# A change to a kernel

A Trainium2 kernel in Tile. Each change is traced through the code before it is run; then its result is given, and at the end why.

## The inputs

From the reference program:

~~~python
kernel_name = 'mk_conv_seq_d2_conv_nchw512_f4ee38'
~~~

The reference program's inputs, by name, type and shape:

~~~text
x: float32 [8, 512, 32, 32]
L0_conv_gn_weight: float32 [512]
L0_conv_gn_bias: float32 [512]
L0_conv_w_qkv: float32 [1536, 512]
L0_conv_b_qkv: float32 [1536]
L0_conv_w_proj: float32 [512, 512]
L0_conv_b_proj: float32 [512]
L1_conv_gamma: float32 [512]
L1_conv_beta: float32 [512]
L1_conv_q_w: float32 [512, 512]
L1_conv_q_b: float32 [512]
L1_conv_k_w: float32 [512, 512]
L1_conv_k_b: float32 [512]
L1_conv_v_w: float32 [512, 512]
L1_conv_v_b: float32 [512]
L1_conv_p_w: float32 [512, 512]
L1_conv_p_b: float32 [512]
~~~

## The kernel

This version passes the check below. Parts that the changes do not touch are left out, as marked.

~~~python
from contextlib import ExitStack
import concourse.bass as bass
import concourse.tile as tile
from concourse import mybir
from concourse.bass import ds, ts
from concourse.masks import make_identity
from concourse._compat import with_exitstack
F32 = mybir.dt.float32
I32 = mybir.dt.int32
AF = mybir.ActivationFunctionType
ALU = mybir.AluOpType
AX = mybir.AxisListType
P = 128
EPS = 1e-5
ORDER = (1, 5, 2, 6, 7, 3, 4)
NBIG = 32
RECIPROCALS_MIN, RECIPROCALS_MAX = 1e-20, 1e20
PARAMS = ["gn_w0", "gn_b0", "bq0", "bk0", "bv0", "bp0", "gn_w1", "gn_b1", "bq1", "bk1", "bv1", "bp1"]
@with_exitstack
def two_attention_blocks_kernel(
    ctx: ExitStack,
    tc: tile.TileContext,
    x: bass.AP,
    w: bass.AP,
    params: bass.AP,
    gmat: bass.AP,
    out: bass.AP,
):
    nc = tc.nc
    B, C, T = x.shape
    KC = C // P
    HT = T // 2
    NS = T // P
    const = ctx.enter_context(tc.tile_pool(name="const", bufs=1))
    small = ctx.enter_context(tc.tile_pool(name="small", bufs=3))
    par = const.tile([P, 4 * len(PARAMS)], F32, name="par")
    nc.scalar.dma_start(par, params)
    gm = const.tile([P, 2, P], F32, name="gm")
    nc.scalar.dma_start(gm, gmat.rearrange("l p m -> p l m"))
    ident = const.tile([P, P], F32, name="ident")
    make_identity(nc, ident)
    ones = const.tile([P, P], F32, name="ones")
    nc.vector.memset(ones, 1.0)
    mhalf = const.tile([P, KC], F32, name="mhalf")
    nc.vector.memset(mhalf, -0.5)
    low_recs = const.tile([P, 2, P], F32, name="low_recs")
    nc.vector.memset(low_recs, 1.0)
    all_recs = const.tile([P, 2, P], F32, name="all_recs")
    nc.gpsimd.memset(all_recs, 0.0)
    def matmul(*args, **kw):
        tc.keep_in_program_order(nc.tensor.matmul(*args, **kw))
    def transpose(*args):
        tc.keep_in_program_order(nc.tensor.transpose(*args))
    def pcols(name):
        i = 4 * PARAMS.index(name)
        return par[:, i : i + 4]
    def pcol(name, c):
        return pcols(name)[:, c : c + 1]
    ubias = const.tile([P, KC], F32, name="ubias")
    obias = [const.tile([P, KC], F32, name=f"obias{i}") for i in range(2)]
    dram = ctx.enter_context(tc.tile_pool(name="dram", bufs=1, space=bass.MemoryType.DRAM))
    products = {n: dram.tile([C, C], F32, name=f"product_{n}") for n in "mz"}
    weights = {"q": w[0], "k": w[1], "v": w[2], "p": w[3], **products}
    class GroupNorm:
        def __init__(self, layer, uid, pinned=False):
            self.layer, self.uid, self.pinned = layer, uid, pinned
            self.mv = small.tile([P, KC, 2], F32, tag="mv", name=f"mv_{uid}")
            self.st = [None] * KC
        def half_stats(self, c, half, xh):
            if self.st[c] is None:
                self.st[c] = small.tile([P, 2, 6], F32, tag="bnst", bufs=8, name=f"bnst_{self.uid}_{c}")
            stats = nc.vector.bn_stats(self.st[c][:, half, :], xh)
            if self.pinned:
                tc.keep_in_program_order(stats)
        def end_stats(self, c):
            nc.vector.bn_aggr(self.mv[:, c, :], self.st[c])
        def stats(self, c, xt):
            for i in range(2):
                self.half_stats(c, i, xt[:, ts(i, HT)])
            self.end_stats(c)
        def group_mean(self, ps):
            mean, var = self.mv[:, :, 0], self.mv[:, :, 1]
            matmul(ps, gm[:, self.layer, :], mean, start=True, stop=True)
            self.gmean = small.tile([P, KC], F32, tag="gmean", name=f"gmean_{self.uid}")
            nc.vector.tensor_copy(self.gmean, ps)
            d = small.tile([P, KC], F32, tag="d", name=f"d_{self.uid}")
            nc.vector.tensor_sub(d, mean, self.gmean)
            d2 = small.tile([P, KC], F32, tag="d2", name=f"d2_{self.uid}")
            nc.vector.tensor_mul(d2, d, d)
            self.dv = small.tile([P, KC], F32, tag="dv", name=f"dv_{self.uid}")
            nc.vector.tensor_add(self.dv, d2, var)
        def affine(self, ps):
            matmul(ps, gm[:, self.layer, :], self.dv, start=True, stop=True)
            ve = small.tile([P, KC], F32, tag="ve", name=f"ve_{self.uid}")
            nc.vector.tensor_scalar(ve, ps, EPS, None, ALU.add)
            rstd = small.tile([P, KC], F32, tag="rstd", name=f"rstd_{self.uid}")
            nc.gpsimd.tensor_tensor(rstd, ve, mhalf, ALU.pow)
            self.s = small.tile([P, KC], F32, tag="s", bufs=4, name=f"s_{self.uid}")
            nc.gpsimd.tensor_tensor(self.s, rstd, pcols(f"gn_w{self.layer}"), ALU.mult)
            ms = small.tile([P, KC], F32, tag="ms", name=f"ms_{self.uid}")
            nc.gpsimd.tensor_tensor(ms, self.gmean, self.s, ALU.mult)
            self.b = small.tile([P, KC], F32, tag="b", bufs=4, name=f"b_{self.uid}")
            nc.gpsimd.tensor_tensor(self.b, pcols(f"gn_b{self.layer}"), ms, ALU.subtract)
        def apply(self, engine, dst, src, c):
            s, b = self.s[:, c : c + 1], self.b[:, c : c + 1]
            if engine is nc.scalar:
                tc.keep_in_program_order(nc.scalar.activation(dst, src, AF.Identity, bias=b, scale=s))
            else:
                engine.tensor_scalar(dst, src, s, b, ALU.mult, ALU.add)
    def left_sums(lo, hi, s124, add, sub):
        n = len(lo)
        s1, s2, s4 = ([f(j) for j in range(n)] for f in s124)
        a11, a21, a12, a22 = [l[0] for l in lo], [l[1] for l in lo], [h[0] for h in hi], [h[1] for h in hi]
        steps = [lambda j=j: add(s1[j], a21[j], a22[j]) for j in range(n)]
        steps += [lambda j=j: sub(s2[j], s1[j], a11[j]) for j in range(n)]
        steps += [lambda j=j: sub(a21[j], a11[j], a21[j]) for j in range(n)]
        steps += [lambda j=j: sub(s4[j], a12[j], s2[j]) for j in range(n)]
        return {1: a11, 2: a12, 3: s4, 4: a22, 5: s1, 6: s2, 7: a21}, steps
    def right_sums(lo, hi, t124, sub):
        n = len(lo)
        t1, t2, t4 = ([f(j) for j in range(n)] for f in t124)
        b11, b12, b21, b22 = [l[0] for l in lo], [l[1] for l in lo], [h[0] for h in hi], [h[1] for h in hi]
        steps = [lambda j=j: sub(t1[j], b12[j], b11[j]) for j in range(n)]
        steps += [lambda j=j: sub(t2[j], b22[j], t1[j]) for j in range(n)]
        steps += [lambda j=j: sub(b12[j], b22[j], b12[j]) for j in range(n)]
        steps += [lambda j=j: sub(t4[j], b21[j], t2[j]) for j in range(n)]
        return {1: b11, 2: b21, 3: b22, 4: t4, 5: t1, 6: t2, 7: b12}, steps
    def main_path(ctx):
        big = ctx.enter_context(tc.tile_pool(name="big", bufs=NBIG))
        wpool = ctx.enter_context(tc.tile_pool(name="wpool", bufs=3))
        upool = ctx.enter_context(tc.tile_pool(name="upool", bufs=1))
        rpool = ctx.enter_context(tc.tile_pool(name="rpool", bufs=2))
        rowpool = ctx.enter_context(tc.tile_pool(name="rows", bufs=3, space=bass.MemoryType.DRAM))
        spool = ctx.enter_context(tc.tile_pool(name="spill", bufs=2, space=bass.MemoryType.DRAM))
        ps_acc = ctx.enter_context(tc.tile_pool(name="ps_acc", bufs=2, space=bass.MemoryType.PSUM))
        def big_tile(name, shape=(P, T)):
            return big.tile(list(shape), F32, tag="big", name=name)
        def pair_tile(name):
            return big_tile(name, (P, 2, HT))
        def acc_tile(name):
            return ps_acc.tile([P, HT], F32, tag="acc", name=name)
        ps_pools = []
        ps_stack = ctx.enter_context(ExitStack())
        def psum_pools(stage, bufs):
            finish()
            ps_stack.close()
            ps_pools[:] = [
                ps_stack.enter_context(
                    tc.tile_pool(name=f"ps_{stage}_{n}", bufs=bufs, space=bass.MemoryType.PSUM)
                ) for n in "abc"
            ]
        def load_x(b, c, what):
            t = big_tile(f"{what}_{b}_{c}")
            nc.sync.dma_start(t, x[b, c * P : (c + 1) * P, :])
            return t
        background = []
        def run_background(n):
            for _ in range(min(n, len(background))):
                background.pop(0)()
        tail = []
        def finish():
            while tail:
                tail.pop(0)()
        def wino(uid, mm, done, middle=(6, 2, 5, 7), hooks=(), after=(), back=2):
# ... lines 165 to 167 left out
            def u_tile(what, i):
                return upool.tile([P, HT], F32, tag=f"{what}{i}", bufs=2 if what == "t" else 1, name=f"{what}{i}_{uid}")
            def upper(t, i, what):
                t[i] = u_tile(what, i)
                nc.vector.tensor_add(t[i], ps["b", i], t1[i])
            def step(p):
                n = bank[p]
                for i in range(2):
                    start = (n, i) not in ps
                    if start:
                        ps[n, i] = ps_pools["abc".index(n)].tile([P, HT], F32, tag="ps", name=f"ps{n}{i}_{uid}")
# ... lines 179 to 182 left out
                    elif p == 2:
                        done(i, 0, 0, ps["a", i], None)
                    elif p == 6:
                        upper(u2, i, "u")
# ... lines 187 to 191 left out
                    elif p == 3:
                        done(i, 0, 1, ps["c", i], u2[i])
                run_background(back)
                for f in hooks.pop(0) if hooks else ():
                    f()
            step(1)
            finish()
            for p in middle:
                step(p)
            tail.extend([lambda: step(4), lambda: step(3), *after])
        wdram = {n: dram.tile([P, 7, 2, C // 2], F32, name=f"sums_{n}") for n in weights}
        def weight_factors(t):
            return {p: t[:, ORDER.index(p), :, :] for p in range(1, 8)}
        def prepare(n):
            t = wpool.tile([P, 7, 2, C // 2], F32, tag="w", name=f"prepare_{n}")
            half = lambda kh, mh: weights[n][ts(kh, C // 2), ts(mh, C // 2)].rearrange("(k p) m -> p k m", p=P)
            f = weight_factors(t)
            for p, kh, mh in ((1, 0, 0), (7, 0, 1), (4, 1, 1), (2, 1, 0)):
                nc.sync.dma_start(f[p], half(kh, mh))
            _, steps = left_sums(
                [(f[1], f[7])], [(f[2], f[4])], (lambda j: f[5], lambda j: f[6], lambda j: f[3]),
                lambda *a: tc.keep_in_program_order(nc.vector.tensor_add(*a)),
                lambda *a: tc.keep_in_program_order(nc.vector.tensor_sub(*a)),
            )
            return t, steps
        def keep(n, t):
            nc.sync.dma_start(wdram[n], t)
        wdram2 = {n: dram.tile([P, 7, 7, P], F32, name=f"sums2_{n}") for n in "qkmv"}
        def keep2(n, t, engine=nc.gpsimd):
            if engine is nc.gpsimd:
                u = wpool.tile([P, 4, 7, P], F32, tag="w", name=f"prepare2_{n}")
                u = [u[:, i, :, :] for i in range(4)]
            else:
                u = [big_tile(f"prepare2_{n}_{i}", (P, 7, P)) for i in range(4)]
            quarter = lambda k, i: t[:, :, k, ts(i, P)]
            a11, a21, a12, a22 = quarter(0, 0), quarter(0, 1), quarter(1, 0), quarter(1, 1)
            s1, s2, s3, s4 = u
            for dst, x, y, op in (
                (s1, a21, a22, ALU.add), (s2, s1, a11, ALU.subtract), (s3, a11, a21, ALU.subtract),
                (s4, a12, s2, ALU.subtract),
            ):
                tc.keep_in_program_order(engine.tensor_tensor(dst, x, y, op))
            for j, f in enumerate((a11, a12, s4, a22, s1, s2, s3)):
                nc.sync.dma_start(wdram2[n][:, :, j, :], f)
        twice = {n: [(n, 0), (n, 1)] for n in wdram2}
        layer0 = [*twice["v"], *twice["k"], *twice["q"]]
        uses = ["p", *layer0] if B > 1 else ["p"]
        for b in range(1, B):
            uses += ["p", *twice["m"], "z"] + (layer0 if b + 1 < B else [])
        uses += [*twice["m"], "z"]
        loaded = []
        def load_weight():
            if uses:
                n = uses.pop(0)
                t = wpool.tile([P, 7 * C], F32, tag="w", name=f"w_{n[0]}_{len(uses)}")
                if isinstance(n, tuple):
                    t = t.rearrange("p (i j m) -> p i j m", i=4, j=7)
                    i = n[1]
                    t = t[:, : 4 - i]
                    nc.sync.dma_start(t, wdram2[n[0]][:, 4 * i : 4 + 3 * i])
                else:
                    t = t.rearrange("p (i k m) -> p i k m", i=7, k=2)
                    nc.sync.dma_start(t, wdram[n])
                loaded.append((n, t))
        def weight_part(n):
            name, t = loaded.pop(0)
            assert name == n
            return t
        def weight(n):
            return weight_factors(weight_part(n))
        def image_factors(h, uid, sub=nc.vector.tensor_sub):
            tiles = [pair_tile(f"t{i}_{uid}") for i in (1, 2, 4)]
            halves = lambda t: (t[:, :HT], t[:, HT:])
            return right_sums(
                [halves(t) for t in h[:2]], [halves(t) for t in h[2:]],
                [lambda j, t=t: t[:, j, :] for t in tiles], sub,
            )
        def by_channel(wf, hf, uid, done, **kw):
            def mm(p, i, ps, start):
                for k in range(2):
                    matmul(ps, wf[p][:, k, ts(i, P)], hf[p][k], start=start and k == 0, stop=k == 1, skip_group_check=True)
            wino(uid, mm, done, **kw)
        def by_token(wf, hf, name, **kw):
            out = [big_tile(f"{name}_{j}", (P, 2, C)) for j in range(NS // 2)]
            def mm(p, i, ps, start):
                for jj in range(2):
                    for k in range(2):
                        matmul(
                            ps[:, ts(jj, C // 2)], hf[p][k][:, ts(2 * i + jj, P)], wf[p][:, k, :],
                            start=start and (jj, k) == (0, 0), stop=(jj, k) == (1, 1), skip_group_check=True,
                        )
            def done(i, r, c, ps, u):
                dst = out[2 * c + i][:, :, ts(r, C // 2)]
                src = ps.rearrange("p (a b) -> p a b", a=2)
                if u is None:
                    nc.scalar.copy(dst, src)
                else:
                    nc.vector.tensor_add(dst, src, u.rearrange("p (a b) -> p a b", a=2))
            wino(name, mm, done, **kw)
            return out
        def biased(out, bias):
            def done(i, r, c, ps, u):
                oc = 2 * r + i
                dst = out[oc][:, ts(c, HT)]
                if u is None:
                    nc.scalar.activation(dst, ps, AF.Identity, bias=bias[:, oc : oc + 1])
                else:
                    nc.vector.scalar_tensor_tensor(dst, ps, bias[:, oc : oc + 1], u, ALU.add, ALU.add)
            return done
        def channel_tiles(name):
            return [big_tile(f"{name}_{c}") for c in range(KC)]
        def conv(wf, hf, bias, name, **kw):
            out = channel_tiles(name)
            by_channel(wf, hf, name, biased(out, bias), **kw)
            return out
        def inner_factors(hf, uid, pin=lambda ins: ins):
            f, steps = {}, []
            for p in ORDER:
                t = big_tile(f"inner{p}_{uid}", (P, 4, 2 * P))
                t1, t2, t3, t4 = (t[:, i, :] for i in range(4))
                b11, b12, b21, b22 = (hf[p][k][:, ts(i, 2 * P)] for k in range(2) for i in range(2))
                f[p] = {1: b11, 2: b21, 3: b22, 4: t4, 5: t1, 6: t2, 7: t3}
                def make(ops=((t1, b12, b11), (t2, b22, t1), (t3, b22, b12), (t4, b21, t2))):
                    for dst, x, y in ops:
                        pin(nc.gpsimd.tensor_tensor(dst, x, y, ALU.subtract))
                steps.append(make)
            return f, steps
        def query_factors(f, uid):
            t = big_tile(f"inner_{uid}", (P, 4, 2 * P))
            s1, s2, s3, s4 = (t[:, i, :] for i in range(4))
            a11, a21, a12, a22 = (f[k][:, ts(i, 2 * P)] for k in range(2) for i in range(2))
            for dst, x, y, op in (
                (s1, a21, a22, ALU.add), (s2, s1, a11, ALU.subtract), (s3, a11, a21, ALU.subtract),
                (s4, a12, s2, ALU.subtract),
            ):
                tc.keep_in_program_order(nc.gpsimd.tensor_tensor(dst, x, y, op))
            return {1: a11, 2: a12, 3: s4, 4: a22, 5: s1, 6: s2, 7: s3}
        def inner_steps(uid, parity, k, mm, add, y, x, extra, after7, final, early=()):
            ps, tmp = {}, {}
            def bank(n):
                ps[n] = ps_pools["abc".index(n)].tile([P, 2, 2 * P], F32, tag="ps", name=f"ps{n}_{uid}")[:, :k, :]
            def keep_tmp(what, tag):
                tmp[what] = upool.tile([P, 2, 2 * P], F32, tag=f"{tag}{parity}", name=f"{what}_{uid}")[:, :k, :]
                return tmp[what]
            def put(dst, n, at):
                if x is None:
                    (d,) = dst
                    nc.scalar.copy(d, ps[n])
                else:
                    add(dst, ps[n], x(*at))
# ... lines 342 to 382 left out
            tail.extend(final)
        def conv2(n, f, bias, name, hooks=(), after=(), by_tokens=False):
            out = channel_tiles(name)
            hooks = list(hooks)
            def blocks(places, r, cc):
                if len(places) == 2 and places[0][0] == places[1][0] and places[0][1] < places[1][1]:
                    t = out[2 * places[0][0] + r].rearrange("p (c q n) -> p c q n", c=2, q=2)
                    return [t[:, :, cc, :]]
                return [
                    out[2 * i + r].rearrange("p (c q n) -> p c q n", c=2, q=2)[:, c : c + 1, cc, :] for i, c in places
                ]
            def add(dst, ps, x):
                n = max(len(dst), len(x))
                for i in range(n):
                    d = dst[i] if len(dst) == n else dst[0][:, i : i + 1, :]
                    psi = ps[:, i : i + 1, :] if n > 1 else ps
                    xi = x[i] if len(x) == n else x[0][:, i : i + 1, :]
                    if isinstance(d, tuple):
                        d, oc = d
                        nc.vector.scalar_tensor_tensor(d, psi, bias[:, oc : oc + 1], xi, ALU.add, ALU.add)
                    else:
                        nc.vector.tensor_add(d, psi, xi)
            def more(dst, x, y, r, cc):
                (d,), (x,), (y,) = (blocks([at], r, cc) for at in (dst, x, y))
                nc.gpsimd.tensor_tensor(d, x, y, ALU.add)
            def biased_half(i, c):
                if bias is not None:
                    for r in range(2):
                        oc = 2 * i + r
                        t = out[oc][:, ts(c, HT)]
                        tc.keep_in_program_order(nc.scalar.activation(t, t, AF.Identity, bias=bias[:, oc : oc + 1]))
            def pair(s, products, y, x, final):
                def written(r, cc):
                    to = blocks(y, r, cc)
                    if s < 3 or bias is None:
                        return to
                    return [(t, 2 * i + r) for t, (i, _) in zip(to, y)]
                w = weights2[s // 2][:, (0, 2, 0, 1)[s] :]
                def mm(ps, j, start):
                    for i, p in enumerate(products):
                        wt = w[:, i, j - 1, :]
                        if not by_tokens:
                            matmul(ps[:, i, :], wt, f[p][j], start=start and i == 0, stop=True, skip_group_check=True)
                            continue
                        for h in range(2):
                            matmul(
                                ps[:, i, ts(h, P)], f[p][j][:, ts(h, P)], wt,
                                start=start and (i, h) == (0, 0), stop=True, skip_group_check=True,
                            )
                def extra(r, cc, read, done):
                    if products == (7,):
                        if read:
                            more((0, 1), (0, 1), (1, 1), r, cc)
                        if done:
                            more((1, 1), (1, 0), (1, 1), r, cc)
# ... lines 438 to 448 left out
        def reciprocals(total, uid, across, queue=nc.sync):
            sums = acc_tile(f"sums_{uid}")[:, : 2 * P].rearrange("p (a b) -> p a b", a=2)
            for i in range(4):
                matmul(sums[ts(i, 32), :, :], ones[:, :32], total[:, :, ts(i, P)], start=True, stop=True)
            rc = rpool.tile([P, 2, P], F32, tag="rc", name=f"rc_{uid}")
            nc.vector.reciprocal(rc, sums)
            nc.vector.tensor_tensor(low_recs, low_recs, rc, ALU.min)
            nc.gpsimd.tensor_tensor(all_recs, all_recs, rc, ALU.add)
            rows = rowpool.tile([2, 4, P], F32, tag="rows", name=f"rows_{uid}")
            queue.dma_start(rows.rearrange("j i n -> i j n"), rc[0:P:32, :, :])
            if across:
                r = pair_tile(f"r_{uid}")
                for j in range(2):
                    row = rows[j : j + 1].rearrange("j i n -> j (i n)")
                    queue.dma_start(r[:, j, :], row.to_broadcast([P, HT]))
            else:
                r = rpool.tile([P, HT], F32, tag="r", name=f"r_{uid}")
                for j in range(2):
                    row = rows[j : j + 1].rearrange("j i n -> j (i n)")
                    queue.dma_start(r[ts(j, 64), :], row.to_broadcast([64, HT]))
            return r
        def attention0(b, q, k, v, a, extra):
            n = 0
            for hp in range(KC):
                for tb in (0, 1) if hp < KC - 1 else (1, 0):
# ... lines 474 to 476 left out
                    for s in range(NS):
                        sc = ps_pools[(0, 2, 1)[n % 3]].tile([P, 2, HT], F32, tag="sc", name=f"sc_{uid}_{s}")
# ... lines 479 to 494 left out
                    for s in range(NS):
                        for j in range(2):
# ... lines 497 to 499 left out
                            )
                    for f in extra.pop(0) if extra else ():
                        f()
                    dst = a[hp][:, ts(tb, HT)]
                    nc.scalar.copy(dst, av)
                    last = (hp, tb) == (KC - 1, 0)
                    r = reciprocals(total, uid, False, nc.scalar if last else nc.sync)
                    if not last:
                        nc.gpsimd.tensor_tensor(dst, dst, r, ALU.mult)
                    else:
                        scaled = lambda dst=dst, r=r: tc.keep_in_program_order(nc.vector.tensor_mul(dst, dst, r))
            assert not extra
            return scaled
        def scores1(f, gf, gsteps, first, uid, stats):
            scale = C**-0.5
            e = {(c, cc, r): pair_tile(f"e_{uid}_{c}{cc}{r}") for r in range(2) for c in range(2) for cc in range(2)}
            total = pair_tile(f"sum_{uid}")
            parts = [pair_tile(f"sum{r}_{uid}") for r in range(2)]
            g2 = {1: first}
            def factors(p):
                g2[p] = query_factors(gf[p], f"{p}_{uid}")
            def blocks(at, r, cc):
                return [e[at[1], cc, at[0]][:, :, ts(r, 2 * P)]]
            def add(dst, ps, x):
                nc.vector.tensor_add(dst[0], ps, x[0])
            def more(dst, x, y, r, cc):
                tc.keep_in_program_order(
                    nc.gpsimd.tensor_tensor(blocks(dst, r, cc)[0], blocks(x, r, cc)[0], blocks(y, r, cc)[0], ALU.add)
                )
            def exps(r, c):
                for cc in (1, 0):
                    nc.scalar.activation(e[c, cc, r], e[c, cc, r], AF.Exp, scale=scale)
            def add_up(r, c):
                on = lambda dst, x, y: lambda: tc.keep_in_program_order(nc.gpsimd.tensor_tensor(dst, x, y, ALU.add))
                if r == c:
                    return [on(parts[r], e[c, 0, r], e[c, 1, r])]
                return [
                    *(on(parts[r], parts[r], e[c, cc, r]) for cc in range(2)),
                    on(total[:, r, :], parts[r][:, 0, :], parts[r][:, 1, :]),
                ]
            def product(s, p, y, x, before, small, after7=(), final=()):
                def mm(ps, j, start):
                    for i in range(2):
                        matmul(
                            ps[:, i, :], f[p][j][:, ts(i, P)], g2[p][j], start=start and i == 0, stop=True, skip_group_check=True
                        )
                def extra(r, cc, read, written):
                    if p == 6 and written:
                        more((0, 1), (1, 0), (1, 1), r, cc)
                    if p == 7 and written:
                        more((1, 1), (1, 0), (1, 1), r, cc)
                inner_steps(
                    f"{uid}_{s}", s % 2, 2, mm, add, lambda *at: blocks(y, *at), x and (lambda *at: blocks(x, *at)),
                    extra, after7, final, [lambda: background.extend(small), *(lambda q=q: factors(q) for q in before)],
                )
            product(0, 1, (1, 0), None, [2], stats[:3] + gsteps[:2])
            product(1, 2, (0, 0), (1, 0), [5], gsteps[2:4], (), [lambda: exps(0, 0)])
            product(2, 5, (1, 1), None, [6, 4], gsteps[4:] + stats[3:5])
            product(3, 6, (1, 0), (1, 0), [7, 3], [])
            product(4, 7, (1, 0), (1, 0), [], stats[5:7])
            product(5, 3, (0, 1), (0, 1), [], stats[7:10] + add_up(0, 0), [lambda: exps(1, 1)], [lambda: exps(0, 1)])
            product(
                6, 4, (1, 0), (1, 0), [], stats[10:] + add_up(1, 1) + add_up(0, 1), (),
                [lambda: exps(1, 0), lambda: background.extend(add_up(1, 0) + steps)],
            )
            t = [[pair_tile(f"t{n}_{uid}_{cc}") for cc in range(2)] for n in (1, 2, 4)]
            engines = [nc.vector] * 4 + [nc.gpsimd] * 4
            fs, steps = right_sums(
                [(e[0, cc, 0], e[0, cc, 1]) for cc in range(2)], [(e[1, cc, 0], e[1, cc, 1]) for cc in range(2)],
                [lambda cc, n=n: t[n][cc] for n in range(3)],
                lambda *a: engines.pop(0).tensor_tensor(*a, ALU.subtract),
            )
            return total, {p: [x[:, i, :] for x in fs[p] for i in range(2)] for p in fs}
        def values1(b, zf, ef, r, xt, uid, hooks):
            def mm(p, i, ps, start):
                for k in range(4):
                    matmul(
                        ps, zf[p][k // 2][:, k % 2, ts(i, P)], ef[p][k], start=start and k == 0, stop=k == 3, skip_group_check=True
                    )
            def done(i, row, c, ps, u):
                oc = 2 * row + i
                o = upool.tile([P, HT], F32, tag="o", bufs=2, name=f"o_{uid}_{oc}_{c}")
                if u is None:
                    nc.vector.tensor_mul(o, ps, r[:, c, :])
                else:
                    nc.vector.tensor_add(o, ps, u)
                    nc.vector.tensor_mul(o, o, r[:, c, :])
                xh = xt[oc][:, ts(c, HT)]
                nc.vector.scalar_tensor_tensor(xh, o, obias[1][:, oc : oc + 1], xh, ALU.add, ALU.add)
                nc.sync.dma_start(out[b, oc * P : (oc + 1) * P, ts(c, HT)], xh)
            wino(f"av_{uid}", mm, done, middle=(2, 5, 6, 7), hooks=hooks, back=4)
        def raw(n, i):
            ts_ = [pair_tile(f"raw{n}_{h}") for h in range(2)]
            for kc in range(KC):
                nc.sync.dma_start(ts_[kc // 2][:, kc % 2, :], w[i, ts(kc, P), :])
            return [ts_[kc // 2][:, kc % 2, :] for kc in range(KC)]
        def ps_tile(n, name):
            return acc_tile(name) if n == "acc" else ps_pools["abc".index(n)].tile([P, HT], F32, tag="ps", name=name)
        def spread(f, n):
            for i in range(n):
                f(i, nc.scalar.copy if i % 2 else nc.vector.tensor_copy)
        def natural(wt, nm, banks):
            ts_ = [pair_tile(f"nat{nm}_{h}") for h in range(2)]
            t = [ts_[o // 2][:, o % 2, :] for o in range(KC)]
            pt = [ps_tile(banks[o // 2], f"tr_w{nm}_{o}") for o in range(KC)]
            for kc in range(KC):
                for o in range(KC):
                    transpose(pt[o][:, ts(kc, P)], wt[kc][:, ts(o, P)], ident)
            spread(lambda o, copy: tc.keep_in_program_order(copy(t[o], pt[o])), KC)
            return t
        def product(lhs, rhs, nm, hooks=()):
            hooks = dict(hooks)
            ts_ = [pair_tile(f"prod{nm}_{h}") for h in range(2)]
            for ic in range(KC):
                ps = ps_tile("a", f"ps_w{nm}_{ic}")
                for kc in range(KC):
                    matmul(ps, lhs[kc][:, ts(ic, P)], rhs[kc], start=(kc == 0), stop=(kc == KC - 1))
                    if ic * KC + kc in hooks:
                        hooks[ic * KC + kc]()
                nc.scalar.copy(ts_[ic // 2][:, ic % 2, :], ps)
                if ic % 2:
                    nc.sync.dma_start(
                        products[nm][ts(ic // 2, C // 2), :].rearrange("(kc p) o -> p kc o", p=P), ts_[ic // 2]
                    )
        def bias_products(lhs):
            n = len(lhs)
            ps = acc_tile("ps_bias")
            for kc in range(KC):
                for i, (m, vec) in enumerate(lhs):
                    matmul(ps[32 * i : 32 * i + 1, :], pcol(vec, kc), m[kc], start=(kc == 0), stop=(kc == KC - 1))
            row = big_tile("bias_rows")
            rows = dram.tile([n, C], F32, name="bias_rows_dram")
            for i in range(n):
                nc.vector.tensor_copy(row[32 * i : 32 * i + 1, :C], ps[32 * i : 32 * i + 1, :])
            nc.sync.dma_start(rows, row[0 : 32 * n : 32, :C])
            cols = const.tile([P, n, KC], F32, name="bias_cols")
            for i in range(n):
                nc.sync.dma_start(cols[:, i, :], rows[i].rearrange("(c p) -> p c", p=P))
            return [cols[:, i, :] for i in range(n)]
        def prologue():
            raw_k = raw("k", 5)
            raw_q = raw("q", 4)
            h0 = [load_x(0, c, "h0") for c in range(KC)]
            first = {n: prepare(n) for n in "vqk"}
            wk = natural(raw_k, "k", ("a", "b"))
            wq = natural(raw_q, "q", ("c", "acc"))
            norm = GroupNorm(0, "0_0", pinned=True)
            for c in range(KC):
                norm.stats(c, h0[c])
            hf, steps = image_factors(h0, "h0_0")
            def normed():
                norm.affine(acc_tile("gvar_0_0")[:, :KC])
                for c in range(KC):
                    norm.apply(nc.scalar if c % 2 else nc.gpsimd, h0[c], h0[c], c)
            product(
                wq, wk, "m", {6: lambda: norm.group_mean(acc_tile("gmean_0_0")[:, :KC]), 9: normed},
            )
            raw_v = raw("v", 6)
            raw_p = raw("p", 7)
            for f in first["v"][1]:
                f()
            background.extend(steps)
            for n in "qk":
                background.extend(first[n][1])
            v = by_token(weight_factors(first["v"][0]), hf, "v0_0", middle=(2, 5, 6, 7), back=4)
            finish()
            run_background(len(background))
            keep2("v", first["v"][0], nc.vector)
            x1 = [load_x(1, c, "x1") for c in range(KC)] if B > 1 else []
            norm1 = GroupNorm(0, "0_1")
            background.extend(lambda c=c: norm1.stats(c, x1[c]) for c in range(len(x1)))
            q = conv(weight_factors(first["q"][0]), hf, pcols("bq0"), "q0_0")
            keep2("q", first["q"][0])
            keep2("k", first["k"][0])
            t, steps = prepare("m")
            k = conv(weight_factors(first["k"][0]), hf, pcols("bk0"), "k0_0", hooks=[[], [], [], [], steps])
            finish()
            keep2("m", t)
            raw_p0 = raw("p0", 3)
            wv = natural(raw_v, "v", "bc")
            norm1.group_mean(acc_tile("gmean_0_1")[:, :KC])
            product(wv, raw_p, "z")
            norm1.affine(acc_tile("gvar_0_1")[:, :KC])
            bias = bias_products([(wk, "bq1"), (raw_p, "bv1"), (raw_p0, "bv0")])
            later = []
            for n in "pz":
                t, steps = prepare(n)
                later.append(steps)
                later.append([lambda n=n, t=t: keep(n, t), load_weight])
            later.append([
                lambda: tc.keep_in_program_order(nc.vector.tensor_copy(ubias, bias[0])),
                lambda: tc.keep_in_program_order(nc.vector.tensor_add(obias[1], bias[1], pcols("bp1"))),
                lambda: tc.keep_in_program_order(nc.vector.tensor_add(obias[0], bias[2], pcols("bp0"))),
                load_weight,
            ])
            return lambda s, head: v[s // 2][:, s % 2, ts(head, 64)], q, k, norm1, later
        psum_pools("first", 2)
        v, q, k, norm0, later = prologue()
        spills = {}
        def load_again(b, c, what):
            t = big_tile(f"{what}_{b}_{c}")
            nc.sync.dma_start(t, spills[b][c])
            return t
        def all_background():
            run_background(len(background))
        def begun(load, norm, b, what):
            t = [None] * KC
            def start(c):
                t[c] = load(b, c, what)
            return (
                t, [lambda c=c: start(c) for c in range(KC)],
                [lambda c=c: norm.apply(nc.scalar, t[c], t[c], c) for c in range(KC)],
            )
        def factors_ahead(h, loads, applies, uid):
            made, hooks = {}, [[] for _ in range(5)]
            def begin():
                for f in loads:
                    f()
                hf, t = image_factors(h, uid)
                made["inner"], inner = inner_factors(hf, uid)
                hooks[1] += applies[:1]
                hooks[2] += [applies[1], inner[0], *t[:2]]
                hooks[3] += [*applies[2:], inner[1], *t[2:4]]
                hooks[4] += [*inner[2:4], lambda: background.extend([*t[4:6], *inner[4:6], *t[6:], inner[6]])]
            hooks[0].append(begin)
            return hooks, made
        def projection(b, af, xt, hooks=()):
            norm = GroupNorm(1, f"1_{b}", pinned=b > 0)
            stats, rest = [], []
            def residual(i, r, c, ps, u):
                oc = 2 * r + i
                xh = xt[oc][:, ts(c, HT)]
                tc.keep_in_program_order(
                    nc.vector.scalar_tensor_tensor(xh, ps, obias[0][:, oc : oc + 1], xh, ALU.add, ALU.add)
                )
                if (r, c) == (1, 1):
                    rest.append(lambda: tc.keep_in_program_order(nc.vector.tensor_add(xh, xh, u)))
                elif u is not None:
                    nc.vector.tensor_add(xh, xh, u)
                stats.append(lambda: norm.half_stats(oc, c, xh))
                if c == 1 - r:
                    stats.append(lambda: norm.end_stats(oc))
            def add_rest():
                for f in rest:
                    f()
            def store():
                spills[b] = spool.tile([KC, P, T], F32, tag="spill", name=f"spill_{b}")
                for c in range(KC):
                    nc.sync.dma_start(spills[b][c], xt[c])
            by_channel(
                weight("p"), af, f"p_{b}", residual, middle=(5, 6, 7, 2), hooks=[[], [], hooks, [], [add_rest]],
                after=[load_weight, store],
            )
            return norm, stats
        def norm_hooks(norm, uid):
            return [
                [], [all_background], [lambda: norm.group_mean(acc_tile(f"gmean_{uid}")[:, :KC])],
                [lambda: norm.affine(acc_tile(f"gvar_{uid}")[:, :KC])],
            ]
        def values(b, f, hooks=()):
            norm = None
            if b + 1 < B:
                norm = GroupNorm(0, f"0_{b + 1}")
                for c in range(KC):
                    background.append(lambda c=c: norm.stats(c, load_x(b + 1, c, "ahead")))
            v = conv2("v", f, None, f"v0_{b}", hooks, by_tokens=True)
            return lambda s, head: v[head // 2][:, s * P + head % 2 * 64 : s * P + head % 2 * 64 + 64], norm
        def keys_and_queries(b, f, norm, hooks):
            mean, affine = [], []
            if norm:
                mean.append(lambda: norm.group_mean(acc_tile(f"gmean_0_{b + 1}")[:, :KC]))
                affine.append(lambda: norm.affine(acc_tile(f"gvar_0_{b + 1}")[:, :KC]))
            if hooks:
                k = conv2("k", f, None, f"k0_{b}", hooks)
                q = conv2("q", f, pcols("bq0"), f"q0_{b}", [[all_background], mean, affine])
            else:
                k = conv2("k", f, None, f"k0_{b}", [[all_background, *mean], [], [], affine])
                q = conv2("q", f, pcols("bq0"), f"q0_{b}")
            return q, k
        def layer1_scores(b, inner):
            g = conv2("m", inner, ubias, f"g1_{b}")
            stiles = [pair_tile(f"sg{i}_{b}") for i in (1, 2, 4)]
            halves = lambda t: (t[:, :HT], t[:, HT:])
            gf, gsteps = left_sums(
                [halves(t) for t in g[:2]], [halves(t) for t in g[2:]],
                [lambda j, t=t: t[:, j, :] for t in stiles], nc.vector.tensor_add, nc.vector.tensor_sub,
            )
            return gf, gsteps
        def layer1_rest(b, inner, gf, gsteps, stats, hooks, ahead):
            first = query_factors(gf[1], f"1_1_{b}")
            total, ef = scores1(inner, gf, gsteps, first, f"1_{b}", stats)
            state = {}
            def sums():
                state["r"] = reciprocals(total, f"1_{b}", True)
            z = by_token(
                weight("z"), hf, f"z1_{b}", hooks=[*hooks, [sums]], back=3,
                after=[load_weight, lambda: background.extend(zsteps)],
            )
            all_background()
            xt = [load_again(b, c, "x") for c in range(KC)]
            stiles = [big_tile(f"sz{i}_{b}", (P, 2, 2, C // 2)) for i in (1, 2, 4)]
            halves = lambda t: (t[:, :, : C // 2], t[:, :, C // 2 :])
            zf, zsteps = left_sums(
                [halves(t) for t in z[:2]], [halves(t) for t in z[2:]],
                [lambda j, t=t: t[:, j, :, :] for t in stiles], nc.vector.tensor_add, nc.vector.tensor_sub,
            )
            values1(b, zf, ef, state["r"], xt, f"1_{b}", ahead)
        for b in range(B):
            extra = [[] for _ in range(2 * 2 * KC)]
            for i, fs in enumerate(later):
                extra[i] += fs
            later = []
            h, loads, applies = [], [], []
            if b > 0:
                h, loads, applies = begun(load_again, norm1, b - 1, "h1")
            elif B > 1:
                h, loads, applies = begun(load_x, norm0, 1, "h0")
            for f in loads:
                f()
            for i, f in enumerate(applies):
                extra[2 * i + 1].append(f)
            a = channel_tiles(f"a0_{b}")
            here = lambda *t: tc.keep_in_program_order(nc.vector.tensor_sub(*t))
            af, steps = image_factors(a, f"a_{b}", here)
            if b > 0:
                hf, t = image_factors(h, f"h1_{b - 1}", here)
                for i, fs in enumerate((t[:1], t[1:2], (t[2], t[4]), (t[6], t[3]), (t[5], t[7]), steps[:2], steps[2:4])):
                    extra[2 * i + 3] += fs
            elif B > 1:
                hf, t = image_factors(h, "h0_1", here)
                for i, fs in enumerate((t[:2], (t[2], t[4]), (t[6], t[3]), (t[5], t[7], *steps[:2]), steps[2:4])):
                    extra[2 * i + 7] += fs
            psum_pools(f"attention_{b}", 1)
            scaled = attention0(b, q, k, v, a, extra)
# ... lines 834 to 837 left out
            xt = [load_x(b, c, "x") for c in range(KC)]
            if B > 1:
                inner, sums2 = inner_factors(hf, f"h1_{b - 1}" if b > 0 else "h0_1", tc.keep_in_program_order)
                for f in sums2:
                    f()
                norm1, stats = projection(b, af, xt, [scaled, steps[7]])
            if b > 0:
                gf, gsteps = layer1_scores(b - 1, inner)
                _, _, mean, affine = norm_hooks(norm1, f"1_{b}")
                if b + 1 < B:
                    h, loads, applies = begun(load_x, norm0, b + 1, "h0")
                    ahead, made = factors_ahead(h, loads, applies, f"h0_{b + 1}")
                else:
                    h, loads, applies = begun(load_again, norm1, b, "h1")
                    ahead = [loads, *([f] for f in applies)]
                layer1_rest(b - 1, inner, gf, gsteps, stats, [[], mean, [], affine], ahead)
                if b + 1 < B:
                    v, norm0 = values(b + 1, made["inner"])
                    q, k = keys_and_queries(b + 1, made["inner"], norm0, ())
            elif B > 1:
                v, norm0 = values(1, inner)
                hooks = norm_hooks(norm1, "1_0")
                hooks[0].append(lambda: background.extend(stats))
                q, k = keys_and_queries(1, inner, norm0, hooks)
            else:
                for f in (*steps[:7], scaled, steps[7]):
                    f()
                all_background()
                norm1, stats = projection(0, af, xt)
                finish()
                background.extend(stats)
                for f in sum(norm_hooks(norm1, "1_0"), []):
                    f()
                h, loads, applies = begun(load_again, norm1, 0, "h1")
                for f in loads + applies:
                    f()
        hf, steps = image_factors(h, f"h1_{B - 1}")
        inner, sums2 = inner_factors(hf, f"h1_{B - 1}")
        for f in steps + sums2:
            f()
        gf, gsteps = layer1_scores(B - 1, inner)
        layer1_rest(B - 1, inner, gf, gsteps, [], [[]] * 4, ())
        finish()
        good = small.tile([P, 2], F32, tag="good", name="good")
        for i, (t, op, limit, within) in enumerate(
            ((low_recs, ALU.min, RECIPROCALS_MIN, ALU.is_ge), (all_recs, ALU.add, RECIPROCALS_MAX, ALU.is_le))
        ):
            extreme = small.tile([P, 1], F32, tag="extreme", name=f"extreme{i}")
            nc.vector.tensor_reduce(extreme, t, AX.XY, op)
            nc.vector.tensor_scalar(good[:, i : i + 1], extreme, limit, None, within)
        both = small.tile([P, 1], F32, tag="both", name="both")
        nc.vector.tensor_mul(both, good[:, 0:1], good[:, 1:2])
        ps = acc_tile("ps_good")
        matmul(ps[0:1, 0:1], both, ones[:, 0:1], start=True, stop=True)
        nc.vector.tensor_scalar(flag, ps[0:1, 0:1], -1.0, float(P), ALU.mult, ALU.add)
    def general_path(b, ctx):
        imgs = ctx.enter_context(tc.tile_pool(name="gimg", bufs=1))
        qkpool = ctx.enter_context(tc.tile_pool(name="gqka", bufs=1))
        work = ctx.enter_context(tc.tile_pool(name="gwork", bufs=2))
        ps_sc = ctx.enter_context(tc.tile_pool(name="gps_sc", bufs=2, space=bass.MemoryType.PSUM))
        ps_acc = ctx.enter_context(tc.tile_pool(name="gps_acc", bufs=2, space=bass.MemoryType.PSUM))
        wpool = ctx.enter_context(tc.tile_pool(name="gw", bufs=2))
        def weight(n):
            t = wpool.tile([P, KC, C], F32, tag="w", name=f"g_w_{n}")
            nc.sync.dma_start(t, weights[n].rearrange("(kc p) o -> p kc o", p=P))
            return t
        def acc_tile(name):
            return ps_acc.tile([P, HT], F32, tag="acc", name=name)
        def normed(layer, xt):
            norm = GroupNorm(layer, f"general_{layer}")
            for c in range(KC):
                norm.stats(c, xt[c])
            norm.group_mean(acc_tile(f"g_gmean_{layer}")[:, :KC])
            norm.affine(acc_tile(f"g_gvar_{layer}")[:, :KC])
            h = [imgs.tile([P, T], F32, tag=f"h{c}", name=f"g_h{layer}_{c}") for c in range(KC)]
            for c in range(KC):
                norm.apply(nc.vector, h[c], xt[c], c)
            return h
        def by_channel(wt, h, biases, name):
            t = [qkpool.tile([P, T], F32, tag=f"{name}{oc}", name=f"g_{name}_{oc}") for oc in range(KC)]
            for oc in range(KC):
                for th in range(2):
                    ps = acc_tile(f"g_ps_{name}_{oc}_{th}")
                    for kc in range(KC):
                        nc.tensor.matmul(
                            ps, wt[:, kc, ts(oc, P)], h[kc][:, ts(th, HT)], start=(kc == 0), stop=(kc == KC - 1)
                        )
                    nc.vector.tensor_scalar(t[oc][:, ts(th, HT)], ps, biases[:, oc : oc + 1], None, ALU.add)
            return t
        def by_token(wt, h, name):
            t = qkpool.tile([P, NS, C], F32, tag="v", name=f"g_{name}")
            for s in range(NS):
                ps = acc_tile(f"g_ps_{name}_{s}")
                for kc in range(KC):
                    nc.tensor.matmul(ps, h[kc][:, ts(s, P)], wt[:, kc, :], start=(kc == 0), stop=(kc == KC - 1))
                nc.vector.tensor_copy(t[:, s, :], ps)
            return t
        def softmax_transposed(score, scale, uid):
            sc = ps_sc.tile([P, T], F32, tag="sc", name=f"g_sc_{uid}")
            for sh in range(2):
                score(sc[:, ts(sh, HT)], sh)
            top = work.tile([P, 1], F32, tag="top", name=f"g_top_{uid}")
            nc.vector.tensor_reduce(top, sc, AX.X, ALU.max)
            ntop = work.tile([P, 1], F32, tag="ntop", name=f"g_ntop_{uid}")
            nc.vector.tensor_scalar(ntop, top, -scale, None, ALU.mult)
            e = work.tile([P, T], F32, tag="e", name=f"g_e_{uid}")
            rsum = work.tile([P, 1], F32, tag="rsum", name=f"g_rsum_{uid}")
            nc.scalar.activation(e, sc, AF.Exp, bias=ntop, scale=scale, accum_out=rsum)
            rinv = work.tile([P, 1], F32, tag="rinv", name=f"g_rinv_{uid}")
            nc.vector.reciprocal(rinv, rsum)
            nc.vector.tensor_scalar(e, e, rinv, None, ALU.mult)
            eT = work.tile([P, NS, P], F32, tag="eT", name=f"g_eT_{uid}")
# ... lines 950 to 955 left out
        xt = [imgs.tile([P, T], F32, tag=f"x{c}", name=f"g_x_{c}") for c in range(KC)]
# ... lines 957 to 962 left out
        a = [qkpool.tile([P, T], F32, tag=f"a{c}", name=f"g_a_{c}") for c in range(KC)]
# ... lines 964 to 968 left out
                    def score(dst, sh, rows=rows):
                        nc.tensor.matmul(dst, q[hp][rows, ts(t, P)], k[hp][rows, ts(sh, HT)], start=True, stop=True)
# ... lines 971 to 991 left out
            def score(dst, sh):
                for kc in range(KC):
                    nc.tensor.matmul(
                        dst, g[kc][:, ts(t, P)], h[kc][:, ts(sh, HT)], start=(kc == 0), stop=(kc == KC - 1)
                    )
# ... lines 997 to 1007 left out
    flag = const.tile([1, 1], I32, name="flag")
# ... lines 1009 to 1014 left out
def kernel(**inputs):
# ... lines 1016 to 1019 left out
    B, C, H, W = x.shape
    NH, KC = 8, C // P
# ... lines 1022 to 1042 left out
    args = [nc.dram_tensor(n, a.shape, mybir.dt.from_np(a.dtype), kind="ExternalInput").ap() for n, a in arrays.items()]
    args.append(nc.dram_tensor("out", (B, C, H * W), F32, kind="ExternalOutput").ap())
# ... lines 1045 to 1049 left out
~~~

## The check

Each version is built for the chip and then run in the instruction-level simulator with its race detector on. The run must end, and the outputs must be finite and agree with the reference within bounds. A version can fail by a data race, a semaphore race, a deadlock, NaN or inf, wrong values, a read of memory that it has not written, or a refusal by the build. The simulator fills memory that was never written with NaN and refuses most reads of bytes that still belong to an earlier tile. Tile gives a tile its slot at its first write; tiles of one tag take their slots in the order in which the code first writes them, while other ready work may be reordered; a deadlock over slots is found when the kernel is built.

## Change 1, to the kernel above

~~~diff
--- before.py
+++ after.py
@@ -13,7 +13,7 @@
 P = 128
 EPS = 1e-5
 ORDER = (1, 5, 2, 6, 7, 3, 4)
-NBIG = 32
+NBIG = 33
 RECIPROCALS_MIN, RECIPROCALS_MAX = 1e-20, 1e20
 PARAMS = ["gn_w0", "gn_b0", "bq0", "bk0", "bv0", "bp0", "gn_w1", "gn_b1", "bq1", "bk1", "bv1", "bp1"]
 @with_exitstack
@@ -216,7 +216,7 @@
             return t, steps
         def keep(n, t):
             nc.sync.dma_start(wdram[n], t)
-        wdram2 = {n: dram.tile([P, 7, 7, P], F32, name=f"sums2_{n}") for n in "qkmv"}
+        wdram2 = {n: dram.tile([P, 7, 7, P], F32, name=f"sums2_{n}") for n in "qkmvz"}
         def keep2(n, t, engine=nc.gpsimd):
             if engine is nc.gpsimd:
                 u = wpool.tile([P, 4, 7, P], F32, tag="w", name=f"prepare2_{n}")
@@ -237,8 +237,8 @@
         layer0 = [*twice["v"], *twice["k"], *twice["q"]]
         uses = ["p", *layer0] if B > 1 else ["p"]
         for b in range(1, B):
-            uses += ["p", *twice["m"], "z"] + (layer0 if b + 1 < B else [])
-        uses += [*twice["m"], "z"]
+            uses += ["p", *twice["m"], *twice["z"]] + (layer0 if b + 1 < B else [])
+        uses += [*twice["m"], *twice["z"]]
         loaded = []
         def load_weight():
             if uses:
@@ -560,7 +560,7 @@
             product(5, 3, (0, 1), (0, 1), [], stats[7:10] + add_up(0, 0), [lambda: exps(1, 1)], [lambda: exps(0, 1)])
             product(
                 6, 4, (1, 0), (1, 0), [], stats[10:] + add_up(1, 1) + add_up(0, 1), (),
-                [lambda: exps(1, 0), lambda: background.extend(add_up(1, 0) + steps)],
+                [lambda: exps(1, 0), lambda: background.extend(add_up(1, 0) + steps[:4])],
             )
             t = [[pair_tile(f"t{n}_{uid}_{cc}") for cc in range(2)] for n in (1, 2, 4)]
             engines = [nc.vector] * 4 + [nc.gpsimd] * 4
@@ -569,12 +569,12 @@
                 [lambda cc, n=n: t[n][cc] for n in range(3)],
                 lambda *a: engines.pop(0).tensor_tensor(*a, ALU.subtract),
             )
-            return total, {p: [x[:, i, :] for x in fs[p] for i in range(2)] for p in fs}
+            return total, {p: [x[:, i, :] for x in fs[p] for i in range(2)] for p in fs}, steps[4:]
         def values1(b, zf, ef, r, xt, uid, hooks):
             def mm(p, i, ps, start):
                 for k in range(4):
                     matmul(
-                        ps, zf[p][k // 2][:, k % 2, ts(i, P)], ef[p][k], start=start and k == 0, stop=k == 3, skip_group_check=True
+                        ps, zf[p][i][:, ts(k, P)], ef[p][k], start=start and k == 0, stop=k == 3, skip_group_check=True
                     )
             def done(i, row, c, ps, u):
                 oc = 2 * row + i
@@ -682,10 +682,10 @@
             norm1.affine(acc_tile("gvar_0_1")[:, :KC])
             bias = bias_products([(wk, "bq1"), (raw_p, "bv1"), (raw_p0, "bv0")])
             later = []
-            for n in "pz":
+            for n, store in ("p", keep), ("z", keep2):
                 t, steps = prepare(n)
                 later.append(steps)
-                later.append([lambda n=n, t=t: keep(n, t), load_weight])
+                later.append([lambda n=n, t=t, store=store: store(n, t), load_weight])
             later.append([
                 lambda: tc.keep_in_program_order(nc.vector.tensor_copy(ubias, bias[0])),
                 lambda: tc.keep_in_program_order(nc.vector.tensor_add(obias[1], bias[1], pcols("bp1"))),
@@ -787,21 +787,21 @@
             return gf, gsteps
         def layer1_rest(b, inner, gf, gsteps, stats, hooks, ahead):
             first = query_factors(gf[1], f"1_1_{b}")
-            total, ef = scores1(inner, gf, gsteps, first, f"1_{b}", stats)
+            total, ef, esteps = scores1(inner, gf, gsteps, first, f"1_{b}", stats)
             state = {}
             def sums():
                 state["r"] = reciprocals(total, f"1_{b}", True)
-            z = by_token(
-                weight("z"), hf, f"z1_{b}", hooks=[*hooks, [sums]], back=3,
-                after=[load_weight, lambda: background.extend(zsteps)],
+            z = conv2(
+                "z", inner, None, f"z1_{b}", [*hooks[:2], [*hooks[2], sums], hooks[3]],
+                after=[lambda: background.extend(zsteps + esteps)], by_tokens=True,
             )
             all_background()
             xt = [load_again(b, c, "x") for c in range(KC)]
-            stiles = [big_tile(f"sz{i}_{b}", (P, 2, 2, C // 2)) for i in (1, 2, 4)]
-            halves = lambda t: (t[:, :, : C // 2], t[:, :, C // 2 :])
+            stiles = [pair_tile(f"sz{i}_{b}") for i in (1, 2, 4)]
+            halves = lambda i, h: (z[i][:, ts(h, HT)], z[2 + i][:, ts(h, HT)])
             zf, zsteps = left_sums(
-                [halves(t) for t in z[:2]], [halves(t) for t in z[2:]],
-                [lambda j, t=t: t[:, j, :, :] for t in stiles], nc.vector.tensor_add, nc.vector.tensor_sub,
+                [halves(i, 0) for i in range(2)], [halves(i, 1) for i in range(2)],
+                [lambda j, t=t: t[:, j, :] for t in stiles], nc.vector.tensor_add, nc.vector.tensor_sub,
             )
             values1(b, zf, ef, state["r"], xt, f"1_{b}", ahead)
         for b in range(B):
@@ -850,7 +850,7 @@
                 else:
                     h, loads, applies = begun(load_again, norm1, b, "h1")
                     ahead = [loads, *([f] for f in applies)]
-                layer1_rest(b - 1, inner, gf, gsteps, stats, [[], mean, [], affine], ahead)
+                layer1_rest(b - 1, inner, gf, gsteps, stats, [mean, affine, [], []], ahead)
                 if b + 1 < B:
                     v, norm0 = values(b + 1, made["inner"])
                     q, k = keys_and_queries(b + 1, made["inner"], norm0, ())
~~~

### Trace

1. Hunks in diff order.
- `NBIG`: 32 to 33, SBUF tag "big", one more 4 KiB slot.
- `wdram2` gains a DRAM tile "sums2_z"; `uses` holds `("z",0)`, `("z",1)` in place of "z".
- `scores1`: queues `steps[:4]`, returns `steps[4:]`.
- `values1`: the stationary operand becomes `zf[p][i][:, ts(k, P)]`.
- Prologue: z is stored by `keep2`, which takes a "w" tile and runs on gpsimd.
- `layer1_rest`: z comes from `conv2(..., by_tokens=True)` on `inner`; `sums` sits in hook 2; `after` queues `zsteps + esteps`; `sz` tiles become `pair_tile`.
- Main loop: hooks become `[mean, affine, [], []]`.

2. Is the z layout right? The existing by-token caller reads `v[head // 2][:, s * P + head % 2 * 64 ...]`, so tile oc holds channel block oc, with token block s at columns 128s. `blocks` agrees: `out[2*i+r]` picks the channel block, `(c q n)` the token half and quarter, and `ts(h, P)` the block inside the quarter. In the new code `halves(i, h)` is `(z[i][:, ts(h, HT)], z[2 + i][:, ts(h, HT)])`. So a11[i] is channel block i with token blocks 0-3, a21 is channel blocks 2-3, and a12 is token blocks 4-7. Then `zf[p][i][:, ts(k, P)]` has 128 token partitions of block k and 128 channels, k=0..3, against `ef[p][k]`. This is the same product as the old `zf[p][k // 2][:, k % 2, ts(i, P)]`. The new `sz` slices `t[:, j, :]` are [128,512], matching every a-block.

3. Who writes sums2_z before its first load? `keep2` stores seven j-slices for all seven outer products. `load_weight` reads 0:4 and 4:7. The store is in `later`, placed in `extra[3]` of b=0; the z loads follow p and m in `uses`. The write is traced first. The loop variable is captured by `store=store`. "sums_z" in `wdram` is no longer written, and no `uses` entry names it.

4. Can "w" (three slots) deadlock? First writes run prepare_p, prepare_z, w_p, u_z, w_v0, w_v1 (with B>1). prepare_p ends at `keep("p")` in `extra[1]`, before u_z. At u_z, prepare_z and w_p are live, so the third slot serves. u_z and prepare_z end with the `keep2` stores, giving slots to v0 and v1. The chain depends only on earlier work. The u shape is 4·7·128·4 = 14336 bytes, equal to 7·512·4. The gpsimd operands are SBUF, which the engine may touch.

5. Do weights stay in order? `weight_part` asserts name order. The old `after=[load_weight]` goes, and z now consumes two parts. The lines where `conv2` takes `weights2` and refills are left out; v, k, q and m already list two entries each in `uses`, so z follows their pattern.

6. Are the deferred factors emitted before their matmuls? `right_sums` with n=2 gives 8 steps: t1,t1,t2,t2, then b12,b12,t4,t4. `engines.pop(0)` gives vector to the first four executed and gpsimd to the rest, still so after the split. `steps[:4]` are drained at the latest by `all_background()` after z. In `values1` with `back=4` and middle (2,5,6,7): step 1 uses a11 and b11; `finish()` queues 12 items. After step 2 come s1,s2; step 5 needs s1 and t1. After step 5 come a21 in place and s4; step 6 needs s2,t2. After step 6 run all four esteps; step 7 needs a21 and the new b12. Steps 4 and 3 need t4 and s4. Each is traced before its reader.

7. Does step 1 of `values1` read z before the `conv2` tail? It reads block (0,0). The weight slices `(0, 2, 0, 1)` over `ORDER` give pairs (1,5), (2,6), (7), (3,4). In the passing pattern product 2 completes (0,0), so pair 1 closes it. The last pair concerns (0,1) and (1,0), and step 2, which reads a12, comes after `finish()`. The lines of `pair` and the use of `after` are partly left out. `after` must run in the tail, since `zsteps` is bound after the call; the wino version and `tail.extend(final)` support that reading without proving it.

8. Is an in-place overwrite early? `esteps` overwrite e[0,cc,1], which `add_up(1, 0)` reads. That sum is queued ahead of `steps[:4]`, so it is emitted long before. `inner` and its `hf` slices are only read by `scores1`, so z sees them intact.

9. Do `mean` and `sums` come too early? `mean` needs the last `end_stats`. `stats[10:]` are the first two items queued by product 6, ahead of the add-ups. `factors(5)` in product 1 needs gsteps[:2], which stand behind three stats in product 0, so a product drains at least five items; two are gone before z's first hook. `sums` needs `add_up(1, 0)`, queued in z's finish: at most a handful ahead, three to run, and hook 2 follows several inner products. The exact drain rate is left out.

10. Does tag "big" deadlock with z reading `inner`? During z: h 4, t 3, inner 7, e 8, total 1, z 4 is 27; with two parts 29; once parts are gone and four e-sums exist, 31. The leftover g2[4] and two g tiles before the finish give at most 32 even if all z tiles existed. `r` replaces `total`, while inner tiles of finished pairs leave. At the `xt` loads: e 8, e-sums 4, z 4, r 1, z's tail 4, xt 4 is 25. Four ahead loads after step 1, with b11's two tiles gone, make 27. Later additions (sz 3, t4 2, ahead factors) meet releases of the tail, t1 and t2. Each count is at most 33. Deferring t4 lowers the peak.

11. Space: big 33·4096 = 135168; w 43008; upool t/u/o 16384; rpool 6144; const about 4500; small about 1800. That is about 207,000 bytes of about 208 KiB (usable, by the Trainium skill's SBUF page). Tags used in `inner_steps` are partly left out, so the total cannot be closed; two wholly new parity tags would exceed it, one would not.

12. PSUM: z uses the same `ps` tiles and pinned matmuls as the by-token v. Start flags at `(i, h) == (0, 0)` clear the bank once; other columns overwrite, as the PSUM page of the Trainium skill describes.

13. Weighing: no certain fault. The riskiest new read is step 7's `ef[7]`, closed by `back=4` emitting `esteps` after step 6. Remaining doubts are the SBUF total and the unseen drain rate. The forecast is a pass.

Verdict before the run: it passes the check (chance of passing: 77 in 100).

### Result

The version passed the check. It also gave the right result on a Trainium2 chip.

## Why change 1 passed

A near version read memory that it had not written, or went out of bounds:

~~~text
RuntimeError: Attempt to read data for sbuf tensor sz1_0_3517 (id: 527) accessed memory that's potentially conflicting with
  - h1_0_1_2070 (line 137, id: 319)
~~~

From that version to this one:

~~~diff
--- before.py
+++ after.py
@@ -794,5 +794,5 @@
             z = conv2(
                 "z", inner, None, f"z1_{b}", [*hooks[:2], [*hooks[2], sums], hooks[3]],
-                after=[lambda: background.extend(esteps + zsteps)], by_tokens=True,
+                after=[lambda: background.extend(zsteps + esteps)], by_tokens=True,
             )
             all_background()
~~~

The easiest place to break is the order of the 12 items that z's tail hands to the background. `values1` runs `middle=(2, 5, 6, 7)` with `back=4`, and `wino` calls `finish()` after `step(1)`, so only four items run between the matmuls of factor 2 and those of factor 5. Factor 5 reads `zf[5]`, the s1 slices of the first `stiles` tile, `sz1_0` for b=0.

`background.extend(zsteps + esteps)` puts the two s1 adds and two s2 subtractions in that window. The a21 and s4 steps follow before factor 6, and the four `esteps` after factor 6, before factor 7 reads `ef[7]`.

The near version's `esteps + zsteps` spends the window on the four `esteps`, so s1 is not yet written in the trace when its matmul is traced. The simulator refuses a read of `sz1_0` whose bytes still conflict with `h1_0_1`. The message names tiles, not the reader; factor 5's matmul is the likely one. The rule comes from the code (a matmul must be traced after the write it depends on) and from the check's stated refusal of an earlier tile's bytes.

The trace in hindsight. The forecast was right. Step 6 decided it: it emits 12 items in fours and places s1 and s2 before factor 5, which is what the near version loses. Step 13 named factor 7's `ef[7]` as riskiest; the near run broke at an `sz1_0` read instead, which step 6 had also closed. Steps 5, 7 and 9 rested partly on left-out lines of `conv2`, `pair` and `inner_steps`: the part order, `after` running in the tail, and the drain rate. Step 11 could not complete its SBUF sum of about 207,000 bytes against about 208 KiB. The pass settles these as far as the simulator shows, and the chip run gave the right result.

To carry over. When a change appends deferred work to a queue drained a fixed number of items per step, list which items run before each matmul and check that the operands of the next factor are among them, since swapping two lists can leave a tile unwritten at its first read.
